# A preamble of indirect, register-indexed and broadcast DMAs ahead of the attention phase, with a DRAM scratch table and three new semaphores

A Trainium2 kernel in raw Bass, reviewed for correctness before it was run.

## The reference

~~~python
import numpy as np
import jax
import jax.numpy as jnp
def _softmax(x, axis=-1):
    return jax.nn.softmax(x, axis=axis)
def _gelu(x):
    return jax.nn.gelu(x, approximate=True)
def _silu(x):
    return jax.nn.silu(x)
def _sigmoid(x):
    return jax.nn.sigmoid(x)
def _layernorm(x, axis=-1, eps=1e-05):
    m = jnp.mean(x, axis=axis, keepdims=True)
    v = jnp.var(x, axis=axis, keepdims=True)
    return (x - m) / jnp.sqrt(v + eps)
def _scatter_add(tgt, idx, src, axis=0):
    return tgt.at[idx].add(src)
def _segment_sum(src, seg, n):
    return jax.ops.segment_sum(src, seg, n)
kernel_name = 'mk_flamingo_gated_d1_seqx_r4_e6a9f2'
def setup_inputs(seed: int=0):
    np.random.seed(seed)
    _w = jnp.asarray
    def _rec_inputs():
        import jax
        import jax.numpy as jnp
        _rk = jax.random.key(seed)
        x = -0.0005207 + 1.001 * jax.random.normal(jax.random.fold_in(_rk, 1), (4, 512, 256), jnp.float32)
        _lenS = 512 - jax.random.randint(jax.random.fold_in(_rk, 7), (4,), 0, max(1, 512 // 4) + 1, jnp.int32)
        _lenS2 = 1024 - jax.random.randint(jax.random.fold_in(_rk, 8), (4,), 0, max(1, 1024 // 4) + 1, jnp.int32)
        _ctx_1024P = jax.random.normal(jax.random.fold_in(_rk, 11), (4, 16, 256), jnp.float32)
        _ctx_1024c = jax.random.dirichlet(jax.random.fold_in(_rk, 511), 0.3 * jnp.ones((16,), jnp.float32), (4, 1024))
        _ctx_1024t = jnp.einsum('bsk,bkd->bsd', _ctx_1024c, _ctx_1024P)
        _ctx_1024t = _ctx_1024t * jax.lax.rsqrt(jnp.mean(jnp.square(_ctx_1024t)) + 1e-12) * 0.953939
        ctx_1024 = -1.52775e-05 + 0.999936 * (_ctx_1024t + 0.3 * jax.random.normal(jax.random.fold_in(_rk, 611), (4, 1024, 256), jnp.float32))
        _g = jax.random.normal(jax.random.fold_in(_rk, 9001), (2, 1), jnp.float32)
        _g = jnp.sign(_g) * jnp.maximum(jnp.abs(_g), 1.0) + (_g == 0) * 1.0
        g_xattn = _g[0]
        g_ffn = _g[1]
        return (x, ctx_1024, g_xattn, g_ffn)
    x, ctx_1024, g_xattn, g_ffn = _rec_inputs()
    def _L0_xattn_setup():
        import jax, jax.numpy as jnp
        import numpy as np
        DIM = 256
        HEADS = 16
        DHEAD = 64
        INNER = HEADS * DHEAD
        EPS = 1e-05
        def layer_norm(x, g, b):
            mu = jnp.mean(x, axis=-1, keepdims=True)
            var = jnp.mean(jnp.square(x - mu), axis=-1, keepdims=True)
            return (x - mu) * jax.lax.rsqrt(var + EPS) * g + b
        def apply_rope(x, cos, sin):
            d2 = x.shape[-1] // 2
            x1, x2 = (x[..., :d2], x[..., d2:])
            return jnp.concatenate([x1 * cos - x2 * sin, x2 * cos + x1 * sin], axis=-1)
        key = jax.random.key(seed)
        ks = jax.random.split(key, 10)
        B, N, S = (8, 64, 1024)
        latents = jax.random.normal(ks[0], (B, N, DIM), dtype=jnp.float32)
        context = jax.random.normal(ks[1], (B, S, DIM), dtype=jnp.float32)
        cos = jax.random.uniform(ks[2], (S, DHEAD // 2), dtype=jnp.float32)
        sin = jax.random.uniform(ks[3], (S, DHEAD // 2), dtype=jnp.float32)
        init = lambda k, shp, fan_in: jax.random.normal(k, shp, dtype=jnp.float32) / np.sqrt(fan_in)
        return {'latents': latents, 'context': context, 'cos': cos, 'sin': sin, 'ln_lat_g': jnp.ones((DIM,), jnp.float32), 'ln_lat_b': jnp.zeros((DIM,), jnp.float32), 'ln_ctx_g': jnp.ones((DIM,), jnp.float32), 'ln_ctx_b': jnp.zeros((DIM,), jnp.float32), 'Wq': init(ks[4], (DIM, INNER), DIM), 'Wkv': init(ks[5], (DIM, 2 * INNER), DIM), 'Wo': init(ks[6], (INNER, DIM), INNER), 'bo': jnp.zeros((DIM,), jnp.float32)}
    _L0_xattn_all = _L0_xattn_setup()
    _L0_xattn_in = {k: v for k, v in _L0_xattn_all.items() if k in ('cos', 'sin', 'ln_lat_g', 'ln_lat_b', 'ln_ctx_g', 'ln_ctx_b', 'Wq', 'Wkv', 'Wo', 'bo')}
    del _L0_xattn_all
    def _L0_ffn_setup():
        import jax, jax.numpy as jnp
        import numpy as np
        B, S, D, H, E, K = (4, 512, 256, 1024, 4, 2)
        key = jax.random.key(seed)
        ks = jax.random.split(key, 7)
        s1 = 1.0 / np.sqrt(D)
        s2 = 1.0 / np.sqrt(H)
        return {'x': jax.random.normal(ks[0], (B, S, D), jnp.float32), 'w1': jax.random.uniform(ks[1], (E, D, H), jnp.float32, -s1, s1), 'b1': jax.random.uniform(ks[2], (E, H), jnp.float32, -s1, s1), 'w2': jax.random.uniform(ks[3], (E, H, D), jnp.float32, -s2, s2), 'b2': jax.random.uniform(ks[4], (E, D), jnp.float32, -s2, s2), 'wr': jax.random.uniform(ks[5], (D, E), jnp.float32, -s1, s1), 'br': jax.random.uniform(ks[6], (E,), jnp.float32, -s1, s1)}
    _L0_ffn_all = _L0_ffn_setup()
    _L0_ffn_in = {k: v for k, v in _L0_ffn_all.items() if k in ('w1', 'b1', 'w2', 'b2', 'wr', 'br')}
    del _L0_ffn_all
    return {'x': x, 'ctx_1024': ctx_1024, 'g_xattn': g_xattn, 'g_ffn': g_ffn, 'L0_xattn_cos': _L0_xattn_in['cos'], 'L0_xattn_sin': _L0_xattn_in['sin'], 'L0_xattn_ln_lat_g': _L0_xattn_in['ln_lat_g'], 'L0_xattn_ln_lat_b': _L0_xattn_in['ln_lat_b'], 'L0_xattn_ln_ctx_g': _L0_xattn_in['ln_ctx_g'], 'L0_xattn_ln_ctx_b': _L0_xattn_in['ln_ctx_b'], 'L0_xattn_Wq': _L0_xattn_in['Wq'], 'L0_xattn_Wkv': _L0_xattn_in['Wkv'], 'L0_xattn_Wo': _L0_xattn_in['Wo'], 'L0_xattn_bo': _L0_xattn_in['bo'], 'L0_ffn_w1': _L0_ffn_in['w1'], 'L0_ffn_b1': _L0_ffn_in['b1'], 'L0_ffn_w2': _L0_ffn_in['w2'], 'L0_ffn_b2': _L0_ffn_in['b2'], 'L0_ffn_wr': _L0_ffn_in['wr'], 'L0_ffn_br': _L0_ffn_in['br']}
def reference(x, ctx_1024, g_xattn, g_ffn, L0_xattn_cos, L0_xattn_sin, L0_xattn_ln_lat_g, L0_xattn_ln_lat_b, L0_xattn_ln_ctx_g, L0_xattn_ln_ctx_b, L0_xattn_Wq, L0_xattn_Wkv, L0_xattn_Wo, L0_xattn_bo, L0_ffn_w1, L0_ffn_b1, L0_ffn_w2, L0_ffn_b2, L0_ffn_wr, L0_ffn_br):
    import jax
    import jax.numpy as jnp
    def _L0_xattn_ref(latents, context, cos, sin, ln_lat_g, ln_lat_b, ln_ctx_g, ln_ctx_b, Wq, Wkv, Wo, bo):
        import jax, jax.numpy as jnp
        import numpy as np
        DIM = 256
        HEADS = 16
        DHEAD = 64
        INNER = HEADS * DHEAD
        EPS = 1e-05
        def layer_norm(x, g, b):
            mu = jnp.mean(x, axis=-1, keepdims=True)
            var = jnp.mean(jnp.square(x - mu), axis=-1, keepdims=True)
            return (x - mu) * jax.lax.rsqrt(var + EPS) * g + b
        def apply_rope(x, cos, sin):
            d2 = x.shape[-1] // 2
            x1, x2 = (x[..., :d2], x[..., d2:])
            return jnp.concatenate([x1 * cos - x2 * sin, x2 * cos + x1 * sin], axis=-1)
        b, n, _ = latents.shape
        s = context.shape[1]
        lat = layer_norm(latents, ln_lat_g, ln_lat_b)
        ctx = layer_norm(context, ln_ctx_g, ln_ctx_b)
        q = (lat @ Wq).reshape(b, n, HEADS, DHEAD).transpose(0, 2, 1, 3)
        kv = ctx @ Wkv
        k, v = jnp.split(kv, 2, axis=-1)
        k = k.reshape(b, s, HEADS, DHEAD).transpose(0, 2, 1, 3)
        v = v.reshape(b, s, HEADS, DHEAD).transpose(0, 2, 1, 3)
        k = apply_rope(k, cos[None, None], sin[None, None])
        scale = DHEAD ** (-0.5)
        attn = jnp.einsum('bhnd,bhsd->bhns', q, k) * scale
        attn = jnp.clip(attn, -11.0, 11.0)
        attn = jax.nn.softmax(attn, axis=-1)
        out = jnp.einsum('bhns,bhsd->bhnd', attn, v)
        out = out.transpose(0, 2, 1, 3).reshape(b, n, INNER)
        return out @ Wo + bo
    def _L0_ffn_ref(x, w1, b1, w2, b2, wr, br):
        import jax, jax.numpy as jnp
        import numpy as np
        B, S, D, H, E, K = (4, 512, 256, 1024, 4, 2)
        Bx, Sx, Dx = x.shape
        xf = x.reshape(-1, Dx)
        logits = xf @ wr + br
        topk_vals, topk_idx = jax.lax.top_k(logits, K)
        gates = jax.nn.softmax(topk_vals, axis=-1)
        h = jax.nn.gelu(jnp.einsum('nd,edh->enh', xf, w1) + b1[:, None, :], approximate=False)
        y = jnp.einsum('enh,ehd->end', h, w2) + b2[:, None, :]
        c = jnp.einsum('eh,ehd->ed', jax.nn.gelu(b1, approximate=False), w2) + b2
        c_sum = c.sum(axis=0)
        yt = jnp.transpose(y, (1, 0, 2))
        y_sel = jnp.take_along_axis(yt, topk_idx[:, :, None], axis=1)
        c_sel = c[topk_idx]
        out = jnp.einsum('nk,nkd->nd', gates, y_sel - c_sel + c_sum[None, None, :])
        return out.reshape(Bx, Sx, Dx)
    x = x + jnp.tanh(g_xattn[0]) * _L0_xattn_ref(_layernorm(x, axis=-1), ctx_1024, L0_xattn_cos, L0_xattn_sin, L0_xattn_ln_lat_g, L0_xattn_ln_lat_b, L0_xattn_ln_ctx_g, L0_xattn_ln_ctx_b, L0_xattn_Wq, L0_xattn_Wkv, L0_xattn_Wo, L0_xattn_bo)
    x = x + jnp.tanh(g_ffn[0]) * _L0_ffn_ref(_layernorm(x, axis=-1), L0_ffn_w1, L0_ffn_b1, L0_ffn_w2, L0_ffn_b2, L0_ffn_wr, L0_ffn_br)
    return x
_drawn_inputs = setup_inputs
def setup_inputs(seed=0):
    import zlib
    import numpy as np
    out = dict(_drawn_inputs(seed))
    spreads = {'L0_xattn_ln_lat_g': (1.0, 0.6),
     'L0_xattn_ln_lat_b': (0.0, 0.678),
     'L0_xattn_ln_ctx_g': (1.0, 0.2),
     'L0_xattn_ln_ctx_b': (0.0, 0.1),
     'L0_xattn_bo': (0.0, 0.1)}
    factors = {'L0_xattn_cos': 5.664, 'L0_xattn_sin': 5.633, 'L0_ffn_b1': 3.072, 'L0_ffn_br': 2.882}
    for name, (base, spread) in spreads.items():
        noise = np.random.default_rng([zlib.crc32(name.encode()), seed]).standard_normal(out[name].shape)
        drawn = base * np.exp(spread * noise) if base else spread * noise
        out[name] = jnp.asarray(drawn.astype(out[name].dtype))
    for name, factor in factors.items():
        out[name] = (out[name] * factor).astype(out[name].dtype)
    return out
~~~

## The kernel before

This version passed the check below.

Parts that the change does not touch are left out, as marked.

~~~python
from contextlib import ExitStack
import concourse.bass as bass
from concourse import mybir
ALU = mybir.AluOpType
ACT = mybir.ActivationFunctionType
F32 = mybir.dt.float32
F32R = mybir.dt.float32r
EPS = 1e-5
CLIP = 11.0
EXP_LOW, EXP_HIGH = 1.6701700790245659e-05, 59874.14171519782
def flamingo_kernel(nc, x, ctx_in, g_xattn, g_ffn, cos, sin, lat_g, lat_b, ctx_g, ctx_b, w_q, w_kv, w_o, b_o,
                    w_1, b_1, w_2, b_2, w_r, b_r, out):
    P = 128
    B, N, D = x.shape
    S = ctx_in.shape[1]
    INNER = w_q.shape[1]
    HALF = cos.shape[1]
    DH = 2 * HALF
    E, _, HID = w_1.shape
    KT = D // P
    UNITS = INNER // (4 * DH)
    UW = 4 * DH
    ST = S // P
    NT = N // P
    CH = 4
    STEPS = 2 * CH
    BS = UNITS * STEPS
    PAIRS = 2 * UNITS
    MT = HID // P
    assert (P, KT, ST, NT, STEPS, DH, N) == (128, 2, 8, 4, ST, 64, 512)
    with ExitStack() as stack:
        def sb(name, shape, dt=F32):
            return stack.enter_context(nc.sbuf_tensor(name, [P] + shape, dt))
        def ps(name, width):
            return stack.enter_context(nc.psum_tensor(name, [P, width], F32))
        def sem(name):
            return stack.enter_context(nc.semaphore(name))
# ... lines 38 to 143 left out
        l_affd = sem("l_affd")
        l_ready = sem("l_ready")
        wq_high = sem("wq_high")
        wq_ready = sem("wq_ready")
        wo_high = sem("wo_high")
        wo_ready = sem("wo_ready")
        kv_ready = sem("kv_ready")
        kraw_out = sem("kraw_out")
        kv_out = sem("kv_out")
        rot1 = sem("rot1")
        rot2 = sem("rot2")
        rot = sem("rot")
        k_tr = sem("k_tr")
        k_out = sem("k_out")
        k_ready = sem("k_ready")
        q_mm = sem("q_mm")
        q_high = sem("q_high")
        q_ready = sem("q_ready")
        sc_ready = [sem("sc_ready0"), sem("sc_ready1")]
        exp_done = [sem("exp_done0"), sem("exp_done1")]
        clamped = [sem("clamped0"), sem("clamped1")]
        summed = [sem("summed0"), sem("summed1")]
        pv_done = sem("pv_done")
        den_ready = sem("den_ready")
        den_turned = sem("den_turned")
        rec_small = sem("rec_small")
        rec_done = sem("rec_done")
        o_norm = sem("o_norm")
        o_high = sem("o_high")
        o_ready = sem("o_ready")
        wo_mm = sem("wo_mm")
        wo_out = sem("wo_out")
        ld_bo = sem("ld_bo")
        ld_b2 = sem("ld_b2")
        f_ldw = [sem("f_ldw0"), sem("f_ldw1")]
        f_bo = sem("f_bo")
        f_stat = sem("f_stat")
        f_agg = sem("f_agg")
        f_eps = sem("f_eps")
        f_rstd = sem("f_rstd")
        f_norm = sem("f_norm")
        f_tr = sem("f_tr")
        f_raw = sem("f_raw")
        f_xready = sem("f_xready")
        f_lmm = sem("f_lmm")
        f_lout = sem("f_lout")
        f_chain = sem("f_chain")
        f_diff = sem("f_diff")
        f_exp = sem("f_exp")
        gb_done = sem("gb_done")
        gbh = sem("gbh")
        gb_ready = sem("gb_ready")
        w_high = [sem("w_high0"), sem("w_high1")]
        w_ready = [sem("w_ready0"), sem("w_ready1")]
        ld_p = [sem("ld_p0"), sem("ld_p1")]
        p_high = sem("p_high")
        p_ready = sem("p_ready")
        h_mm = sem("h_mm")
        h_act = sem("h_act")
        h_high = sem("h_high")
        h_ready = sem("h_ready")
        y_mm = sem("y_mm")
        y_out = sem("y_out")
        cs_mm = sem("cs_mm")
        cs_chain = sem("cs_chain")
        fin = sem("fin")
        stored = sem("stored")
        def step_no(b, u, s):
            return b * BS + (u * STEPS + s)
        def tile_no(b, t):
            return b * ST + t
        def kv_no(b, u, t):
            return b * BS + (u * ST + t)
        def pair_no(b, p):
            return b * PAIRS + p
        QH = N // 2
        TURN = BS - ST - 6
        NORM, SCALE, LOAD = TURN - 1, TURN - 2, TURN - 4
        L_TURN = TURN + ST
        L_AGG, L_NORM = SCALE - NT - 1, SCALE
        def wait(eng, semaphore, count):
            if not (isinstance(count, int) and count <= 0):
                eng.wait_ge(semaphore, count)
        def k_part(u, t, part):
            return kst[:, u % 2, :, part, t * P:(t + 1) * P]
        ROWS = STEPS + 1
        HALVES = 2 * B
        EARLY = (B - 1) * NT
        PIECE = 2
        PIECES = 4
        def piece_raw(piece):
            return wraw[:, (piece % 2) * 1024:(piece % 2 + 1) * 1024]
        def piece_of(piece, part):
            at = (piece // 2) * 4096 + part * 2048 + (piece % 2) * 1024
            return big[0][:, at:at + 1024]
        def half_at(u, s, last):
            return s if last and u == UNITS - 1 and s < HALVES - 2 else None
        def attention(eng, before, step):
            before()
            for s in range(STEPS):
                step(0, 0, s, False)
            with eng.Fori(0, B - 1) as b:
                for u in range(1, UNITS + 1):
                    for s in range(STEPS):
                        step(b + u // UNITS, u % UNITS, s, False)
            for u in range(1, UNITS):
                for s in range(STEPS):
                    step(B - 1, u, s, True)
        SLOTS = ST + 3
        def is_first(b, u):
            return isinstance(b, int) and b == 0 and u == 0
        def next_unit(b, u):
            return (b, u + 1) if u + 1 < UNITS else (b + 1, 0)
        def next_pair(b, p):
            return (b, p + 1) if p + 1 < PAIRS else (b + 1, 0)
        block = stack.enter_context(nc.Block())
        @block.sync
        def _(sp):
            def bcast(v):
                return v.rearrange("(a n) -> a n", a=1).to_broadcast([P, v.shape[0]])
            def load_ctx(b, t):
                wait(sp, c_tr, tile_no(b, t) - 3)
                src = ctx_in[b] if isinstance(b, int) else ctx_in[bass.ds(b, 1)].rearrange("a s d -> (a s) d")
                sp.dma_start(rows[:, t % 4, :], src[t * P:(t + 1) * P, :]).then_inc(ld_ctx[t % 4], 16)
            def load_wq(b, u):
                if isinstance(b, int) and b * UNITS + u == 1:
                    sp.wait_ge(wq_ready, 1)
                wait(sp, wo_ready, b * UNITS + u - 1)
                sp.dma_start(w_raw[:], w_q[:, u * UW:(u + 1) * UW].rearrange("(k p) n -> p k n", p=P)).then_inc(ld_wq, 16)
            def load_wo(b, u, last):
                if last and u == UNITS - 1:
                    sp.wait_ge(wo_ready, b * UNITS + u)
                else:
                    sp.wait_ge(wq_ready, b * UNITS + u + 2)
                for g in range(4):
                    half, h = g // 2, g % 2
                    at = h * DH + half * 32
                    sp.dma_start(w_raw[g * 32:(g + 1) * 32], w_o[u * UW:(u + 1) * UW, :].rearrange("(q p) n -> p q n", p=P)
                                 [at:at + 32]).then_inc(ld_wo, 16)
            def load_wkv(u):
                for k in range(KT):
                    sp.dma_start(wkv_raw[:, u, k], w_kv[k * P:(k + 1) * P, :].rearrange("p (w n) -> p w n", w=2)
                                 [:, :, u * UW:(u + 1) * UW]).then_inc(ld_w[u], 16)
            def before():
                load_ctx(0, 0)
                load_ctx(0, 1)
                load_wkv(0)
                load_ctx(0, 2)
                sp.dma_start(cosb[:], cos.rearrange("(t p) c -> p t c", p=P)).then_inc(ld_rope, 16)
                sp.dma_start(sinb[:, :, 1, :], sin.rearrange("(t p) c -> p t c", p=P)).then_inc(ld_rope, 16)
                load_ctx(0, 3)
                sp.dma_start(xacc[:, 0:NT, :], x[0].rearrange("(a p) d -> p a d", p=P)).then_inc(ld_x[0], 16)
                load_wq(0, 0)
                for u in range(1, UNITS):
                    load_wkv(u)
                    load_ctx(0, 3 + u)
                for t in range(3 + UNITS, ST):
                    load_ctx(0, t)
                sp.dma_start(gates2[:, 0:1], bcast(g_xattn)).then_inc(ld_small, 16)
                sp.dma_start(gates2[:, 1:2], bcast(g_ffn)).then_inc(ld_small, 16)
                sp.dma_start(brb[:], bcast(b_r)).then_inc(ld_small, 16)
                with nc.allow_non_contiguous_dma(reason="small vectors of the experts"):
                    sp.dma_start(b1t[:], b_1.rearrange("e (m p) -> p (e m)", p=P)).then_inc(ld_small, 16)
                    sp.dma_start(wrt[:], w_r.rearrange("(k p) e -> p k e", p=P)).then_inc(ld_small, 16)
                for t in range(1, B):
                    sp.dma_start(xacc[:, t * NT:(t + 1) * NT, :], x[t].rearrange("(a p) d -> p a d", p=P)).then_inc(ld_x[1], 16)
            def step(b, u, s, last):
                if s == 0:
                    nb, nu = next_unit(b, u)
                    if not (last and u == UNITS - 1):
                        load_wq(nb, nu)
                if s == 4:
                    load_wo(b, u, last)
                i = u * STEPS + s
                if not last and 0 <= i - LOAD < ST:
                    load_ctx(b + 1, i - LOAD)
                if last and i == STEPS:
                    sp.wait_ge(c_ready, B * ST)
                    sp.dma_start(bo_b, bcast(b_o)).then_inc(ld_bo, 16)
                if last and u == UNITS - 1:
                    for piece, at in enumerate((1, 1, 4, 5)):
                        if s == at:
                            load_piece(piece)
            def load_piece(piece):
                sp.wait_ge(pv_done, (B - 1) * BS + BS - STEPS)
                wait(sp, p_ready, piece - 1)
                sp.dma_start(piece_raw(piece).rearrange("p (k n) -> p k n", k=(1, 4)[piece // 2]),
                             (w_1[0], w_2[0])[piece // 2].rearrange("(a k p) n -> a p k n", a=2, p=P)[piece % 2]
                             ).then_inc(ld_p[piece % 2], 16)
            def load_expert(e, half):
                view = (w_1[e].rearrange("(k p) n -> p k n", p=P), w_2[e].rearrange("(m p) n -> p m n", p=P))[half]
                sp.dma_start(wraw[:, half * 2048:(half + 1) * 2048].rearrange("p (k n) -> p k n", k=view.shape[1]),
                             view).then_inc(f_ldw[half], 16)
            attention(sp, before, step)
            sp.wait_ge(p_ready, PIECES)
            load_expert(1, 0)
            sp.wait_ge(pv_done, B * BS)
            load_expert(1, 1)
            sp.wait_ge(rec_done, B * PAIRS)
            sp.dma_start(b2b, b_2.rearrange("(a e) n -> a e n", a=1).to_broadcast([P, E, D])).then_inc(ld_b2, 16)
            for e in range(2, E):
                for half in range(2):
                    sp.wait_ge(w_ready[half], e - 1)
                    load_expert(e, half)
            for t in range(NT):
                sp.wait_ge(fin, t + 1)
                sp.dma_start(out[t].rearrange("(a p) d -> p a d", p=P), xacc[:, t * NT:(t + 1) * NT, :]).then_inc(stored, 16)
            sp.wait_ge(stored, 16 * NT)
        @block.gpsimd
        def _(pool):
            g = nc.gpsimd
            def ctx_scale(b, t):
                pool.wait_ge(c_ag, tile_no(b, t) + 1)
                g.tensor_tensor(c_rs[:, t % 4, 0:1], c_mv[:, t % 4, 1:2], eps[:, 0:1], ALU.add).then_inc(c_e1, 1)
                pool.wait_ge(c_e1, tile_no(b, t) + 1)
                g.tensor_tensor(c_rs[:, t % 4, 1:2], c_rs[:, t % 4, 0:1], mhalf[:, 0:1], ALU.pow).then_inc(c_rstd, 1)
            def lat_scale(b):
                pool.wait_ge(l_ag, b * NT + NT)
                v = l_mv[:, :, 1]
                e1, r, w, e2 = (l_rs[:, i, :] for i in range(4))
                n = [b * 6]
                def chain(ins):
                    n[0] = n[0] + 1
                    ins.then_inc(l_ch, 1)
                    pool.wait_ge(l_ch, n[0])
                chain(g.tensor_tensor(e1, v, eps[:, 0:NT], ALU.add))
                chain(g.tensor_tensor(r, e1, mhalf[:, 0:NT], ALU.pow))
                chain(g.tensor_tensor(w, r, r, ALU.mult))
                chain(g.tensor_tensor(w, w, v, ALU.mult))
                chain(g.tensor_tensor(w, w, eps[:, 0:NT], ALU.add))
                chain(g.tensor_tensor(e2, w, mhalf[:, 0:NT], ALU.pow))
                g.tensor_tensor(e1, e2, r, ALU.mult).then_inc(l_scale, 1)
            def wq_low(b, u):
                pool.wait_ge(wq_high, b * UNITS + u + 1)
                g.tensor_tensor(wq[:, 1], w_raw[:], wq[:, 0].bitcast(F32), ALU.subtract).then_inc(wq_ready, 1)
            def wo_low(b, u):
                pool.wait_ge(wo_high, b * UNITS + u + 1)
                g.tensor_tensor(wo[:, 1], w_raw[:], wo[:, 0].bitcast(F32), ALU.subtract).then_inc(wo_ready, 1)
            def rotate(b, u, t):
                n = kv_no(b, u, t)
                kh = k_raw[:].rearrange("p (h a c) -> p h a c", h=4, a=2)
                pool.wait_ge(kraw_out, n + 1)
                g.tensor_tensor(rot_s[:].rearrange("p (h a c) -> p h a c", h=4, a=2), kh[:, :, ::-1, :],
                                sinb[:, t].unsqueeze(1).to_broadcast([P, 4, 2, HALF]), ALU.mult).then_inc(rot2, 1)
                pool.wait_ge(rot1, n + 1)
                pool.wait_ge(rot2, n + 1)
                g.tensor_tensor(k_rot[:], rot_c[:], rot_s[:], ALU.add).then_inc(rot, 1)
            def rows_scale(t):
                pool.wait_ge(f_agg, NT * (t + 1))
                sl = slice(NT * t, NT * (t + 1))
                g.tensor_tensor(f_rs[:, 0, sl], f_mv[:, sl, 1], eps[:, 0:NT], ALU.add).then_inc(f_eps, 1)
                pool.wait_ge(f_eps, t + 1)
                g.tensor_tensor(f_rs[:, 1, sl], f_rs[:, 0, sl], mhalf[:, 0:NT], ALU.pow).then_inc(f_rstd, 1)
            def x_low(hf):
                pool.wait_ge(f_raw, hf + 1)
                t, sl = hf // 2, slice((hf % 2) * QH, (hf % 2 + 1) * QH)
                g.tensor_tensor(x_t[:, t, 1, :, sl], xt_raw, x_t[:, t, 0, :, sl].bitcast(F32), ALU.subtract).then_inc(f_xready, 1)
            def piece_low(piece):
                pool.wait_ge(p_high, piece + 1)
                g.tensor_tensor(piece_of(piece, 1), piece_raw(piece), piece_of(piece, 0).bitcast(F32),
                                ALU.subtract).then_inc(p_ready, 1)
            def before():
                g.memset(ident[:], 0.0).then_inc(const, 1)
                g.memset(mhalf[:], -0.5).then_inc(const, 1)
                g.memset(eps[:], EPS).then_inc(const, 1)
                g.memset(ones[:], 1.0).then_inc(const, 1)
                pool.wait_ge(const, 4)
                g.affine_select(out=ident[:], in_=ident[:], compare_op=ALU.not_equal, fill=1.0, base=0,
                                pattern=[[-1, P]], channel_multiplier=1).then_inc(const, 1)
                for t in range(SLOTS):
                    if t < ST:
                        ctx_scale(0, t)
                    if t == 3:
                        pool.wait_ge(const, 6)
                    if 0 <= t - 3 < ST:
                        rotate(0, 0, t - 3)
                    if t == 3:
                        lat_scale(0)
                    if t == 5:
                        wq_low(0, 0)
            def step(b, u, s, last):
                i = u * STEPS + s
                make = not (last and u == UNITS - 1)
                if make:
                    rotate(*next_unit(b, u), s)
                if s == 3 and make:
                    wq_low(*next_unit(b, u))
                if s == 7:
                    wo_low(b, u)
                if not last and 0 <= i - SCALE < ST:
                    ctx_scale(b + 1, i - SCALE)
                if not last and i == L_NORM - 1:
                    lat_scale(b + 1)
                if last and i in (ROWS + NT + 1, ROWS + 2 * NT + 1, ROWS + 3 * NT + 1):
                    rows_scale((i - ROWS) // NT - 1)
                if half_at(u, s, last) is not None:
                    x_low(s)
                if last and u == UNITS - 1 and PIECE <= s < PIECE + PIECES:
                    piece_low(s - PIECE)
            attention(pool, before, step)
            rows_scale(B - 1)
            x_low(HALVES - 2)
            x_low(HALVES - 1)
        @block.scalar
        def _(act):
            a = nc.scalar
            def bcast(v):
                return v.rearrange("(a n) -> a n", a=1).to_broadcast([P, v.shape[0]])
            def k_split(b, u, t):
                act.wait_ge(k_tr, kv_no(b, u, t) + 1)
                a.activation(k_part(u, t, 0), tr[:, 0:UW].rearrange("p (j s) -> p j s", j=2), ACT.Copy).then_inc(k_out, 1)
            def kv_evac(b, u, t):
                act.wait_ge(kv_ready, kv_no(b, u, t) + 1)
                wait(act, rot, kv_no(b, u, t))
                a.activation(k_raw[:], kv[:, 0:UW], ACT.Copy).then_inc(kraw_out, 1)
                a.activation(val[:, u % 2, t, :], kv[:, UW:2 * UW], ACT.Copy).then_inc(kv_out, 1)
            def ctx_affine(b, t, bank, high=True):
                act.wait_ge(c_tr, tile_no(b, t) + 1)
                wait(act, c_ready, tile_no(b, t))
                for dst in ((ctx_t[:, 0, :, t * P:(t + 1) * P], c_aff) if high else (c_aff,)):
                    for k in range(KT):
                        last = a.activation(dst[:, k, :], bank[:, k * P:(k + 1) * P], ACT.Identity,
                                            scale=affine[:, 2, k:k + 1], bias=affine[:, 3, k:k + 1])
                last.then_inc(c_affd, 1)
            def lat_affine(b, hf, bank):
                act.wait_ge(l_tr, b * 2 + hf + 1)
                wait(act, l_ready, b * 2 + hf)
                for dst in (lat_t[:, 0, :, hf * QH:(hf + 1) * QH], l_aff):
                    for k in range(KT):
                        last = a.activation(dst[:, k, :], bank[:, k * QH:(k + 1) * QH], ACT.Identity,
                                            scale=affine[:, 0, k:k + 1], bias=affine[:, 1, k:k + 1])
                last.then_inc(l_affd, 1)
            def o_round(b, p):
                act.wait_ge(o_norm, pair_no(b, p) + 1)
                a.activation(o_sp[:, 0, p % 2, :], recip[:], ACT.Copy).then_inc(o_high, 1)
            def wkv_round(u):
                act.wait_ge(ld_w[u], 16 * KT)
                for w in range(2):
                    last = a.activation(wkv[:, 0, :, w * INNER + u * UW:w * INNER + (u + 1) * UW], wkv_raw[:, u, :, w, :],
                                        ACT.Copy)
                last.then_inc(wkv_h, 1)
            def wq_round(b, u):
                act.wait_ge(ld_wq, (b * UNITS + u + 1) * 16)
                a.activation(wq[:, 0], w_raw[:], ACT.Copy).then_inc(wq_high, 1)
            def wo_round(b, u):
                act.wait_ge(ld_wo, (b * UNITS + u + 1) * 64)
                a.activation(wo[:, 0], w_raw[:], ACT.Copy).then_inc(wo_high, 1)
            def q_round(b, p):
                act.wait_ge(q_mm, pair_no(b, p) + 1)
                a.activation(q_sp[:, p % 2, 0, :], mi[:], ACT.Copy).then_inc(q_high, 1)
            def exps(b, u, s, i):
                act.wait_ge(sc_ready[i], step_no(b, u, s) + 1)
                c, q = s % CH, pair_no(b, u * 2 + s // CH)
                wait(act, summed[i], q * 3 + (-1, 0, 1, 1)[c])
                a.activation(prob[:, s % 2, i, :], sc[i][:], ACT.Exp, scale=DH ** -0.5).then_inc(exp_done[i], 1)
            def x_out(hf):
                act.wait_ge(f_tr, hf + 1)
                wait(act, f_xready, hf)
                wait(act, f_lmm, hf)
                t, sl = hf // 2, slice((hf % 2) * QH, (hf % 2 + 1) * QH)
                src = tr[:].rearrange("p (k n) -> p k n", k=KT)
                a.activation(x_t[:, t, 0, :, sl], src, ACT.Copy)
                a.activation(xt_raw, src, ACT.Copy).then_inc(f_raw, 1)
            def piece_round(piece):
                act.wait_ge(ld_p[piece % 2], 16 * (piece // 2 + 1))
                a.activation(piece_of(piece, 0), piece_raw(piece), ACT.Copy).then_inc(p_high, 1)
            def before():
                for i, v in enumerate((lat_g, lat_b, ctx_g, ctx_b)):
                    act.dma_start(affine_raw[i * KT:(i + 1) * KT, :], v.rearrange("(k p) -> k p", p=P)).then_inc(ld_aff, 16)
                wkv_round(0)
                act.wait_ge(aff_turned, 1)
                a.activation(affine[:].rearrange("p v k -> p (v k)"), mi[:, 0:4 * KT], ACT.Copy).then_inc(aff_ready, 1)
                act.wait_ge(aff_ready, 1)
                for t in range(SLOTS):
                    if 0 <= t - 3 < ST:
                        kv_evac(0, 0, t - 3)
                    if 0 <= t - 4 < ST - 1:
                        k_split(0, 0, t - 4)
                    if 0 <= t - 1 < ST:
                        ctx_affine(0, t - 1, sc[0][:, ((t - 1) % 2) * N:((t - 1) % 2 + 1) * N], high=False)
                    if t == 4:
                        wq_round(0, 0)
                    if t in (5, 6):
                        lat_affine(0, t - 5, sc[1][:, (t - 5) * N:(t - 4) * N])
                    if t == 7:
                        q_round(0, 0)
                    if t in (3, 5, 7):
                        wkv_round(t // 2)
            def step(b, u, s, last):
                i = u * STEPS + s
                p, c = u * 2 + s // CH, s % CH
                make = not (last and u == UNITS - 1)
                exps(b, u, s, 0)
                exps(b, u, s, 1)
                if make:
                    kv_evac(*next_unit(b, u), s)
                if s == 0:
                    k_split(b, u, ST - 1)
                elif make:
                    k_split(*next_unit(b, u), s - 1)
                if c == 1 and not (is_first(b, u) and s == 1):
                    o_round(*((b, p - 1) if p else (b - 1, PAIRS - 1)))
                if s == 3 and make:
                    wq_round(*next_unit(b, u))
                if s == 7:
                    wo_round(b, u)
                if is_first(b, u) and s == 4:
                    act.wait_ge(ld_small, 16 * 5)
                    a.activation(gates2[:, 2:4], gates2[:, 0:2], ACT.Tanh).then_inc(tanh_ready, 1)
                if not last and 0 <= i - TURN < ST:
                    ctx_affine(b + 1, i - TURN, tr)
                if not last and 0 <= i - L_TURN < 2:
                    lat_affine(b + 1, i - L_TURN, tr)
                if c == 1 and not (last and p == PAIRS - 1):
                    q_round(*next_pair(b, p))
                if half_at(u, s, last) is not None:
                    x_out(s)
                if last and u == UNITS - 1 and PIECE <= s < PIECE + PIECES:
# ... lines 562 to 585 left out
        def _(dve):
# ... lines 587 to 610 left out
            def lat_stats(b, t):
                first = isinstance(b, int) and b == 0
                dve.wait_ge(ld_x[0 if first else 1], 16 if first else 16 * (B - 1))
                row = xacc[:, t, :] if isinstance(b, int) else xacc[:, bass.ds(b * NT + t, 1), :].rearrange("p a d -> p (a d)")
                v.bn_stats(l_bn[:, t, :], row).then_inc(l_st, 1)
            def lat_aggregate(b, t):
                v.bn_aggr(l_mv[:, t, :], l_bn[:, t, :]).then_inc(l_ag, 1)
            def lat_norm(b, t):
                dve.wait_ge(l_scale, b + 1)
                row = xacc[:, t, :] if isinstance(b, int) else xacc[:, bass.ds(b * NT + t, 1), :].rearrange("p a d -> p (a d)")
                v.tensor_scalar(lat_r[:, t, :], row, l_mv[:, t, 0:1], l_rs[:, 0, t:t + 1],
                                ALU.subtract, ALU.mult).then_inc(l_norm, 1)
# ... lines 623 to 634 left out
            def rot_cos(b, u, t):
                wait(dve, k_tr, kv_no(b, u, t))
                dve.wait_ge(kv_out, kv_no(b, u, t) + 1)
                v.tensor_tensor(rot_c[:].rearrange("p (h c) -> p h c", h=8), kv[:, 0:UW].rearrange("p (h c) -> p h c", h=8),
                                cosb[:, t].unsqueeze(1).to_broadcast([P, 8, HALF]),
                                ALU.mult).then_inc(rot1, 1)
            def q_low(b, p):
# ... lines 642 to 658 left out
            def reciprocals(b, p):
# ... lines 660 to 668 left out
                dve.wait_ge(rec_small, n)
                v.transpose(recip[:], rc[:].unsqueeze(2).to_broadcast([P, N // 32, 32])).then_inc(rec_done, 1)
            def normalise(b, p):
                dve.wait_ge(pv_done, (pair_no(b, p) + 1) * CH)
# ... lines 673 to 678 left out
            def residual(b, u, hf):
# ... lines 680 to 682 left out
                else:
                    dst = xacc[:, bass.ds(b * NT + 2 * hf, 2), :]
                v.scalar_tensor_tensor(dst, mi[:].rearrange("p (a d) -> p a d", a=2), tgate, dst,
                                       ALU.mult, ALU.add).then_inc(wo_out, 1)
            def before():
                for t in range(SLOTS):
# ... lines 689 to 698 left out
                    if t == 2:
                        dve.wait_ge(ld_rope, 16 * 2)
                        v.tensor_scalar(sinb[:, :, 0, :], sinb[:, :, 1, :], -1.0, None, ALU.mult).then_inc(const, 1)
                        dve.wait_ge(const, 6)
                        for i in range(NT):
# ... lines 704 to 800 left out
            def logits(lo, hi, bank):
# ... lines 802 to 804 left out
                v.tensor_tensor(f_logit[:, lo:hi, :], bank[:, 0:(hi - lo) * E].rearrange("p (t e) -> p t e", e=E),
                                brb[:].unsqueeze(1).to_broadcast([P, hi - lo, E]), ALU.add).then_inc(f_lout, 1)
            attention(dve, before, step)
            w1v = [big[i][:, 0:4096].rearrange("p (l n) -> p l n", l=2) for i in range(2)]
# ... lines 809 to 826 left out
            R = B * NT
            def gates_rank(j):
                if j == 0:
                    dve.wait_ge(f_lout, 2)
                    chain(v.tensor_reduce(f_max, f_logit, mybir.AxisListType.X, ALU.max))
                to = f_rank if j == 0 else f_gate
                for lo, hi, op in ((0, j + 1, ALU.is_gt), (j + 1, E, ALU.is_ge)):
                    if hi > lo:
                        chain(v.tensor_tensor(to[:, :, lo:hi], f_logit[:, :, j:j + 1].to_broadcast([P, R, hi - lo]),
                                              f_logit[:, :, lo:hi], op))
                if j:
                    chain(v.tensor_tensor(f_rank, f_rank, f_gate, ALU.add))
                if j == E - 1:
                    v.tensor_tensor(f_logit, f_logit, f_max.unsqueeze(2).to_broadcast([P, R, E]),
                                    ALU.subtract).then_inc(f_diff, 1)
            def gates_last():
                dve.wait_ge(f_exp, 1)
                chain(v.scalar_tensor_tensor(f_gate, f_rank, 2.0, f_tmp, ALU.is_lt, ALU.mult))
                chain(v.tensor_reduce(f_sum, f_gate, mybir.AxisListType.X, ALU.add))
                chain(v.reciprocal(f_inv, f_sum))
                chain(v.scalar_tensor_tensor(f_gate, f_gate, fgate, f_inv.unsqueeze(2).to_broadcast([P, R, E]),
                                             ALU.mult, ALU.mult))
            def b2_sum():
# ... lines 850 to 858 left out
            def biases(e):
                dve.wait_ge(cs_mm, e)
                chain(v.tensor_tensor(csum, hb[3][:, 0:D], csum, ALU.add))
                if e == E - 1:
                    chain(v.tensor_scalar(csum, csum, fgate, None, ALU.mult))
            def hidden(n, e, m):
                dve.wait_ge(h_act, n + 1)
                wait(dve, y_mm, n - 3)
                c = gb[:, e * MT + m:e * MT + m + 1]
                v.tensor_scalar(hid_sp[:, m % 4, 0, :], hid[:, m % 4, :], c, None, ALU.subtract).then_inc(h_high, 1)
                dve.wait_ge(h_high, n + 1)
                v.scalar_tensor_tensor(hid_sp[:, m % 4, 1, :], hid[:, m % 4, :], c, hid_sp[:, m % 4, 0, :].bitcast(F32),
                                       ALU.subtract, ALU.subtract).then_inc(h_ready, 1)
            def combine(e, t, parity):
                dve.wait_ge(y_mm, (t + e * B + 1) * MT)
                for i in range(NT):
                    if isinstance(t, int):
                        row, gate = xacc[:, t * NT + i, :], f_gate[:, t * NT + i, e:e + 1]
                    else:
                        row = xacc[:, bass.ds(t * NT + i, 1), :].rearrange("p a d -> p (a d)")
                        gate = f_gate[:, bass.ds(t * NT + i, 1), e:e + 1].rearrange("p a d -> p (a d)")
                    v.scalar_tensor_tensor(row, yb[parity][i // 2][:, (i % 2) * D:(i % 2 + 1) * D], gate, row,
                                           ALU.mult, ALU.add).then_inc(y_out, 1)
                if e == E - 1:
                    dve.wait_ge(y_out, (t + e * B + 1) * NT)
                    dst = xacc[:, bass.ds(t * NT, NT), :]
                    v.tensor_tensor(dst, dst, csum.unsqueeze(1).to_broadcast([P, NT, D]), ALU.add).then_inc(fin, 1)
            for n in range(B * MT):
                t, m = n // MT, n % MT
# ... lines 888 to 935 left out
        def _(pe):
            mm = nc.tensor.matmul
            def three(dst, lhs, rhs, start, stop, **kw):
                mm(dst, lhs(0), rhs(0), start=start, stop=False, **kw)
                mm(dst, lhs(0), rhs(1), start=False, stop=False, **kw)
                return mm(dst, lhs(1), rhs(0), start=False, stop=stop, **kw)
            def ctx_turn(b, t, bank):
                pe.wait_ge(c_norm, tile_no(b, t) + 1)
# ... lines 944 to 1048 left out
            def step(b, u, s, last):
# ... lines 1050 to 1054 left out
                score(b, u, s, 1)
                if half_at(u, s - 1, last) is not None and s:
                    router(s - 1, kv, 2 * (s - 1))
                if half_at(u, s, last) is not None and s:
                    x_turn(s)
                turned = not last and 0 <= i - TURN - 1 < ST + 2
# ... lines 1061 to 1097 left out
            def hidden(n, e, t, m):
                wait(pe, h_act, n - 3)
                if isinstance(t, int) and n == 3:
                    pe.wait_ge(o_norm, B * PAIRS)
                x_at = x_t[:, t] if isinstance(t, int) else x_t[:, bass.ds(t, 1)].rearrange("p a l k n -> p (a l) k n")
                for k in range(KT):
                    last = three(hb[m % 4], lambda l: w1v[e % 2][:, l, k, m * P:(m + 1) * P], lambda l: x_at[:, l, k, :],
                                 k == 0, k == KT - 1)
                last.then_inc(h_mm, 1)
            def outputs(n, e, t, m, parity):
# ... lines 1108 to 1115 left out
                last.then_inc(y_mm, 1)
            def block_of(e, t, parity, behind=lambda m: None):
                for m in range(3):
                    hidden((t + e * B) * MT + m, e, t, m)
# ... lines 1120 to 1148 left out
            def biases(e, start):
                for m in range(MT):
                    last = three(hb[3][:, 0:D], lambda l: gb_sp[:, l, e * MT + m:e * MT + m + 1].to_broadcast([P, P]),
                                 lambda l: w2v[e % 2][:, l, m, :], start and m == 0, e > 0 and m == MT - 1)
                return last
# ... lines 1154 to 1156 left out
            for t in range(1, B):
                block_of(0, t, t % 2, second_block if t == 1 else lambda m: None)
            pe.wait_ge(gb_ready, 1)
            for e in range(1, E):
# ... lines 1161 to 1169 left out
INPUTS = ["x", "ctx_1024", "g_xattn", "g_ffn", "L0_xattn_cos", "L0_xattn_sin", "L0_xattn_ln_lat_g", "L0_xattn_ln_lat_b",
          "L0_xattn_ln_ctx_g", "L0_xattn_ln_ctx_b", "L0_xattn_Wq", "L0_xattn_Wkv", "L0_xattn_Wo", "L0_xattn_bo",
          "L0_ffn_w1", "L0_ffn_b1", "L0_ffn_w2", "L0_ffn_b2", "L0_ffn_wr", "L0_ffn_br"]
def kernel(**inputs):
    import numpy as np
    import concourse.bacc as bacc
    from concourse.bass_utils import run_bass_kernel_spmd
    nc = bacc.Bacc("TRN2", target_bir_lowering=False, num_devices=1)
    arrays, args = {}, []
    for name in INPUTS:
        value = np.ascontiguousarray(inputs[name])
        arrays[f"in_{name}"] = value
        args.append(nc.dram_tensor(f"in_{name}", value.shape, mybir.dt.from_np(value.dtype), kind="ExternalInput").ap())
    shape = inputs["x"].shape
    args.append(nc.dram_tensor("out", shape, F32, kind="ExternalOutput").ap())
# ... lines 1185 to 1187 left out
~~~

## The change

The change adds a short prologue to the SP and GpSimd streams that exercises the primitives a sparse expert dispatch would need. SP fills a DRAM scratch `xs_d` with zeros, loads an expert number from SBUF into a register, and fetches a slice of that expert's `w_1`. GpSimd builds a row-index table with `iota`, scatters two blocks of rows into the scratch and gathers one block back. None of the new buffers feeds the output, so the rest of the kernel should compute what it did before.

~~~diff
--- before.py
+++ after.py
@@ -255,8 +255,15 @@
         def next_unit(b, u):
             return (b, u + 1) if u + 1 < UNITS else (b + 1, 0)
         def next_pair(b, p):
             return (b, p + 1) if p + 1 < PAIRS else (b + 1, 0)
+        xs_d = nc.dram_tensor("xs_d", [3840, D], F32)
+        tab = sb("tab", [16], mybir.dt.int32)
+        zt = sb("zt", [D])
+        wtest = sb("wtest", [2, 64])
+        pt = sem("pt")
+        pt2 = sem("pt2")
+        pt3 = sem("pt3")
         block = stack.enter_context(nc.Block())
         @block.sync
         def _(sp):
             def bcast(v):
@@ -333,8 +340,13 @@
             def load_expert(e, half):
                 view = (w_1[e].rearrange("(k p) n -> p k n", p=P), w_2[e].rearrange("(m p) n -> p m n", p=P))[half]
                 sp.dma_start(wraw[:, half * 2048:(half + 1) * 2048].rearrange("p (k n) -> p k n", k=view.shape[1]),
                              view).then_inc(f_ldw[half], 16)
+            sp.wait_ge(pt, 2)
+            sp.dma_start(xs_d[:].rearrange("(t p) d -> p t d", p=P), zt[:].unsqueeze(1).to_broadcast([P, 30, D])).then_inc(pt2, 16)
+            e = sp.value_load(tab[0:1, 0:1], min_val=0, max_val=3)
+            sp.dma_start(wtest[:], w_1[bass.ds(e, 1)].rearrange("a (k p) n -> p (a k) n", p=P)[:, :, 0:64]).then_inc(pt2, 16)
+            sp.wait_ge(pt2, 32)
             attention(sp, before, step)
             sp.wait_ge(p_ready, PIECES)
             load_expert(1, 0)
             sp.wait_ge(pv_done, B * BS)
@@ -439,8 +451,19 @@
                 if half_at(u, s, last) is not None:
                     x_low(s)
                 if last and u == UNITS - 1 and PIECE <= s < PIECE + PIECES:
                     piece_low(s - PIECE)
+            g.memset(zt[:], 0.0).then_inc(pt, 1)
+            g.iota(tab[:], pattern=[[128, 16]], base=0, channel_multiplier=1).then_inc(pt, 1)
+            pool.wait_ge(pt2, 16)
+            pool.wait_ge(pt, 2)
+            for j in range(2):
+                g.indirect_dma_start(xs_d[:], bass.IndirectOffsetOnAxis(ap=tab[:, j:j + 1], axis=0), zt[:], None,
+                                     bounds_check=3839, oob_is_err=False).then_inc(pt3, 16)
+            pool.wait_ge(pt3, 32)
+            g.indirect_dma_start(zt[:], None, xs_d[:], bass.IndirectOffsetOnAxis(ap=tab[:, 3:4], axis=0),
+                                 bounds_check=3839, oob_is_err=False).then_inc(pt3, 16)
+            pool.wait_ge(pt3, 48)
             attention(pool, before, step)
             rows_scale(B - 1)
             x_low(HALVES - 2)
             x_low(HALVES - 1)
~~~

## The check

The check is the build for the chip, then a run in the instruction-level simulator with its race detector on. The run must end, and the outputs must be finite and agree with the reference within bounds. The ways it can end:

A. it passes
B. a data race: two accesses to the same memory (SBUF, PSUM or DRAM) that nothing orders, a PSUM bank conflict among them
C. a semaphore race: a wait that different increments can meet, or an increment or clear that is not ordered with a wait and can change what the wait sees
D. deadlock or hang: instructions wait on each other for ever, whether the build finds the cycle, the simulator stops, or the run times out
E. NaN or inf turns up in an output or on the way
F. wrong values: finite, but they differ from the reference by more than the check allows
G. a read of memory that was never written or still holds another tile's data, or an access out of bounds
H. the build refuses the kernel: no space, an operand or instruction that the hardware rules do not allow, or a check of the builder such as low-precision accumulation
I. the chip stops the program with an error

## The review, before the run

**`pt2`, the riskiest place.** Two SP DMAs add 16 each to `pt2`. The first is the fill of `xs_d` from `zt`. The second is `sp.dma_start(wtest[:], w_1[bass.ds(e, 1)]...)`. Between them SP executes only `value_load`, which waits for no DMA, so both transfers are in flight together.

SP waits for the total with `sp.wait_ge(pt2, 32)`, which is sound. GpSimd waits with `pool.wait_ge(pt2, 16)` and means "the fill has landed", but nothing ties the count of 16 to the fill.

The sizes make this concrete. The fill writes 3840 × 256 × 4 B, about 3.9 MB, which is over 10 µs of traffic. The `wtest` load moves 128 × 2 × 64 × 4 B = 64 KB. The later transfer can finish first, or the two can supply part of the 16 each. The Trainium skill, "DMA: Bandwidth & Descriptors", says that completion is not FIFO per issuing engine. It also says that two DMAs in flight on one semaphore can satisfy an intermediate wait before the first has landed.

The rest of the kernel avoids this pattern. `ld_ctx[t % 4]`, `ld_w[u]`, `ld_p[piece % 2]` and `f_ldw[half]` split the semaphore for SP loads that may overlap. `ld_rope` (32), `ld_small` (80) and `ld_wo` (64 per unit) are waited on only at full group totals. The new wait at 16 out of 32 is the exception.

**Consequences for memory.** That wait is the only order between the fill and three later accesses:
- the scatters write `xs_d` rows 0 to 255, which the fill also writes;
- the gather reads `xs_d` rows 384 to 511, which the fill writes;
- the gather writes `zt`, which the fill reads.

If the wait proves nothing, these are data races too. The ambiguous wait comes earlier than any of them.

**`pt`.** `memset` and `iota` add 1 each, in order on one engine. Both waiters ask for 2, the total. `value_load` of `tab[0:1, 0:1]` and the fill's read of `zt` follow that wait. Safe.

**`pt3`.** The two scatters give 32, waited at 32. The gather is issued afterwards and waited at 48. Safe.

**Scatter overlap.** `tab[p, j] = 128*j + p`, so columns 0 and 1 name rows 0–127 and 128–255. They are disjoint and have no repeated index. A detector that charged an indirect write to the whole of `xs_d` could still object to the pair, since no wait separates them.

**Bounds and uninitialised reads.** 30 × 128 = 3840 rows, and the largest row used is 511. `tab[0, 0]` is 0, within 0 to 3. `tab` and `zt` are fully written before use. The gather reads rows the fill covers, provided the fill is complete.

**Shapes.** `zt[:].unsqueeze(1).to_broadcast([P, 30, D])` matches the rearranged scratch. In `p (a k) n` the `a` dim has size 1, so it merges with `k`, and the 64-column slice matches `wtest`. All dtypes agree, so no cast is needed on SP.

**Deadlock.** GpSimd raises `pt` before it waits on anything. SP needs only `pt` and its own DMAs. There is no cycle, and both streams then enter `attention` unchanged.

**Space.** The additions take 64 + 1024 + 512 = 1600 bytes per partition. Most allocations are not shown, and the aliasing (`piece_raw` in `wraw`, for example) suggests a tight budget. A refusal cannot be excluded. Three more semaphores stay below the 256 on the core, of which some are reserved.

**Numerics.** Nothing new reaches `out`.

The least trust belongs to `pool.wait_ge(pt2, 16)`. Giving the fill its own semaphore, or waiting for 32 on GpSimd, would close it.

A 0.10, B 0.14, C 0.60, D 0.02, E 0.01, F 0.01, G 0.02, H 0.09, I 0.01

Forecast: C

## The result

The version failed with a semaphore race.

~~~text
SemaphoreRace: Pool (I-286) waits for semaphore $212 pt2 >= 16, which can be met by SP (I-53) (incremented it to 16) and also by SP (I-67) (incremented it to 32): on hardware the wait may pass after either.
~~~

## The repair

A later version passed the same check. Against the failing version:

~~~diff
--- before.py
+++ after.py
@@ -257,18 +257,19 @@
         def next_pair(b, p):
             return (b, p + 1) if p + 1 < PAIRS else (b + 1, 0)
         xs_d = nc.dram_tensor("xs_d", [3840, D], F32)
         tab = sb("tab", [16], mybir.dt.int32)
         zt = sb("zt", [D])
         wtest = sb("wtest", [2, 64])
         pt = sem("pt")
         pt2 = sem("pt2")
         pt3 = sem("pt3")
+        pt4 = sem("pt4")
         block = stack.enter_context(nc.Block())
         @block.sync
         def _(sp):
             def bcast(v):
                 return v.rearrange("(a n) -> a n", a=1).to_broadcast([P, v.shape[0]])
             def load_ctx(b, t):
                 wait(sp, c_tr, tile_no(b, t) - 3)
                 src = ctx_in[b] if isinstance(b, int) else ctx_in[bass.ds(b, 1)].rearrange("a s d -> (a s) d")
                 sp.dma_start(rows[:, t % 4, :], src[t * P:(t + 1) * P, :]).then_inc(ld_ctx[t % 4], 16)
@@ -338,20 +339,20 @@
                              (w_1[0], w_2[0])[piece // 2].rearrange("(a k p) n -> a p k n", a=2, p=P)[piece % 2]
                              ).then_inc(ld_p[piece % 2], 16)
             def load_expert(e, half):
                 view = (w_1[e].rearrange("(k p) n -> p k n", p=P), w_2[e].rearrange("(m p) n -> p m n", p=P))[half]
                 sp.dma_start(wraw[:, half * 2048:(half + 1) * 2048].rearrange("p (k n) -> p k n", k=view.shape[1]),
                              view).then_inc(f_ldw[half], 16)
             sp.wait_ge(pt, 2)
             sp.dma_start(xs_d[:].rearrange("(t p) d -> p t d", p=P), zt[:].unsqueeze(1).to_broadcast([P, 30, D])).then_inc(pt2, 16)
             e = sp.value_load(tab[0:1, 0:1], min_val=0, max_val=3)
-            sp.dma_start(wtest[:], w_1[bass.ds(e, 1)].rearrange("a (k p) n -> p (a k) n", p=P)[:, :, 0:64]).then_inc(pt2, 16)
-            sp.wait_ge(pt2, 32)
+            sp.dma_start(wtest[:], w_1[bass.ds(e, 1)].rearrange("a (k p) n -> p (a k) n", p=P)[:, :, 0:64]).then_inc(pt4, 16)
+            sp.wait_ge(pt4, 16)
             attention(sp, before, step)
             sp.wait_ge(p_ready, PIECES)
             load_expert(1, 0)
             sp.wait_ge(pv_done, B * BS)
             load_expert(1, 1)
             sp.wait_ge(rec_done, B * PAIRS)
             sp.dma_start(b2b, b_2.rearrange("(a e) n -> a e n", a=1).to_broadcast([P, E, D])).then_inc(ld_b2, 16)
             for e in range(2, E):
                 for half in range(2):
~~~

## Which parts matter

Each of these was run through the same check:

- only the part of the repair at lines 266 to 266 (from `block = stack.enter_context(nc.Block())`) of the failing version: failed with a semaphore race, as before

## Why

The fault is one wait on a shared semaphore. SP issues two DMAs that each end in `.then_inc(pt2, 16)`: the fill of `xs_d` from `zt`, and then the load of `wtest` from `w_1[bass.ds(e, 1)]`. Between them SP runs only `e = sp.value_load(tab[0:1, 0:1], min_val=0, max_val=3)`, which waits for no DMA. Both transfers can therefore be in flight at once. SP's first wait on `pt2` is `sp.wait_ge(pt2, 32)`, after both have been issued.

GpSimd runs `pool.wait_ge(pt2, 16)` before its scatters. That count is half of what the two DMAs supply, 16 + 16 = 32. The wait is meant to say that the fill has landed, but nothing makes the first 16 the fill's.

The message says exactly this. Pool's wait for `pt2 >= 16` can be met by SP I-53, which brought it to 16, and also by SP I-67, which brought it to 32. `pt2` has only these two increments, one each, outside any loop. By their order on SP, I-53 is the fill and I-67 is the `wtest` load. In the simulated run the fill came first, and the checker objects because no line forces that.

SP's own wait at 32 is not accused. It asks for the whole total, so it can pass only when both transfers are done.

The repair changes three lines that act together:
- `pt4 = sem("pt4")` declares a new semaphore.
- The `wtest` load now ends in `.then_inc(pt4, 16)`.
- SP now waits with `sp.wait_ge(pt4, 16)`.

After that, `pt2` has a single increment of 16, from the fill, so `pool.wait_ge(pt2, 16)` can be met by nothing else. `pt4` likewise has one source. SP no longer waits for the fill, but no later SP line touches `xs_d` or `zt`. The engine that does touch them, GpSimd, still waits for it.

This cures the fault, because the wait now proves what its readers need. The two scatters into rows 0 to 255, the gather from rows 384 to 511 and the overwrite of `zt` all follow the completed fill.

The run with only the declaration failed as before, so a new semaphore alone changes nothing. The working part is the move of the increment and of SP's wait. They must move together: with the increment moved and SP still waiting for `pt2` at 32, the count would stop at 16 and SP would wait for ever (not run).

Another repair would be to keep `pt2` and let GpSimd wait for 32 (not run).

The waits on `pt` and `pt3`, the table, the register load, the indirect DMAs and the new buffers have nothing to do with the failure. All of them stand unchanged in the version that passed, which also clears the space, the bounds and the pair of scatters without a wait between them.

The evidence does not show whether the checker would also have reported a data race on `xs_d` or `zt`. The run stopped at the semaphore.

## On a chip

Yes, it could do harm: the Trainium skill, "DMA: Bandwidth & Descriptors", says each DMA engine posts its own +1 and that two DMAs in flight on one semaphore can pass an intermediate wait before the first has landed. Engines that have finished both transfers could fill the count to 16 while others are still filling `xs_d`, so the scatters could be overwritten with stale fill data or the gather could read too early. In this version the scattered and filled rows are zeros, though a gather that comes too early could fetch whatever the scratch held before. None of these rows reaches `out`, so the damage would probably not show in the result; no chip run is shown.

## The review in hindsight

The review was right. The deciding step was to list the increments of `pt2` against its waits and to find 16 asked for out of 32, with only `value_load` between the two DMAs. It also separated this from SP's wait at 32, which is sound, and ranked the semaphore ahead of the data races that follow from it. Its proposal of a separate semaphore is in substance the repair; its other proposal, 32 on GpSimd, is not run.

One argument was too strong: "The later transfer can finish first". Both DMAs have 128 partitions outermost, so by the page it cited each spreads over 16 engines. The same page says an engine's increment lands only after every earlier write from that engine. Taken together, the `wtest` load cannot show all 16 of its increments before the fill's data has landed. The size comparison of 3.9 MB against 64 KB therefore does not carry the point. The second half of that sentence, "the two can supply part of the 16 each", is the mechanism the page supports, and it is enough.

## What to carry to other kernels

When a second DMA is added to a semaphore, add the increments that can be in flight together to the count already reached, and compare the total with every wait on every engine, not only the issuing engine's. A wait for less than that total, but for more than the count already reached, does not name a particular transfer, even when both are issued in order from one engine. Where transfers can be in flight together, give each one that is awaited separately its own semaphore, and move its increment and its waits together; declaring the semaphore alone changed nothing here.
